# A change to a kernel

A Trainium2 kernel in Tile for eight cores. Each change is traced through the code before it is run; then its result is given, and at the end why.

## The kernel

This version passes the check below.

~~~python
import math
import ml_dtypes
import numpy as np
from concourse import bass, mybir
F32 = mybir.dt.float32
BF = mybir.dt.bfloat16
HF = mybir.dt.float16
AF = mybir.ActivationFunctionType
ALU = mybir.AluOpType
AX = mybir.AxisListType
P = 128
T = 512
NT = 4
NH = 16
HD = 8
E = 8
EPS = 1e-5
SQ = 5
_S177 = math.sqrt(177.0)
X3 = 2.0 / 3.0
X1 = X3 * (1 + _S177) / 88
X2 = X3 * (1 + _S177) / 352
X4 = (-271 + 29 * _S177) / (315 * X3)
X5 = 11 * (-1 + _S177) / (1260 * X3)
X6 = 11 * (-9 + _S177) / (5040 * X3)
X7 = (89 - _S177) / (5040 * X3 * X3)
Y2 = (857 - 58 * _S177) / 630
def input_shard_spec():
    return {"L0_attn_x": (("core_a", "core_b", "hbm"), None, None)}
class K:
    pass
def _consts():
    k = np.arange(P)
    ca = np.zeros((P, 2 * P), np.float16)
    ca[:, 0:P] = np.eye(P)
    ca[:, P:] = np.where(k[None, :] > k[:, None], -30000.0, 0.0)
    t = np.arange(T)
    cb = np.zeros((3, 3, 512), np.float32)
    cb[:, 0] = np.stack([np.ones(T), (t // 16) * 16, t % 16])
    slope = np.arange(1, NH + 1) / NH
    cq = cb[:, 1].reshape(3, NH, 32)
    ck = cb[:, 2].reshape(3, NH, 32)
    cq[0, :, 10] = slope
    cq[0, :, 11] = slope
    cq[1, :, 8] = -1
    cq[2, :, 9] = -1
    ck[0, :, 8] = slope
    ck[0, :, 9] = slope
    ck[1, :, 10] = 1
    ck[2, :, 11] = 1
    return ca, cb.reshape(3, 1536).astype(np.float16)
def kernel(tc, ins, outs):
    with tc.sbuf_pool(name="w", bufs=1) as wp, tc.sbuf_pool(name="act", bufs=1) as ap, \
         tc.sbuf_pool(name="rot", bufs=2) as rp, tc.psum_pool(name="ps", bufs=1) as pp:
        _Kernel(tc, ins, outs, wp, ap, rp, pp).build()
class _Kernel:
    def __init__(self, tc, ins, outs, wp, ap, rp, pp):
        self.tc, self.nc, self.out = tc, tc.nc, outs[0]
        self.I = {k[3:]: v for k, v in ins.items()}
        self.wp, self.ap, self.rp, self.pp = wp, ap, rp, pp
        self.last_gelu = None
        self.last_exp = None
    def m(self, shape, dt, name):
        return self.pp.tile(shape, dt, name=name, tag="m", bufs=4)
    def s(self, shape, dt, name):
        return self.pp.tile(shape, dt, name=name, tag="s", bufs=2)
    def after(self, inst, prev):
        if prev is not None:
            self.tc.add_manual_dep(inst.ins, prev.ins.name,
                                   mybir.DependencyInfo(mybir.DependencyClass.NoSync, mybir.DependencyReason.DATA),
                                   reason="table set order")
    def gelu(self, **kw):
        i = self.nc.scalar.activation(func=AF.Gelu, **kw)
        self.after(i, self.last_exp)
        self.last_gelu = i
        return i
    def exp(self, **kw):
        i = self.nc.scalar.activation(func=AF.Exp, **kw)
        self.after(i, self.last_gelu)
        self.last_exp = i
        return i
    def loads(self):
        nc, I, wp = self.nc, self.I, self.wp
        row = lambda a: a.rearrange("(o p) -> o p", o=1)
        ca_np, cb_np = _consts()
        x = self.ap.tile([P, 2, 2, P], BF, name="x")
        xr = I["attn_x"][0].rearrange("(h p t) c -> p h t c", h=2, t=2)
        nc.sync.dma_start(out=x[:, 0], in_=xr[:, 0])
        ca = wp.tile([P, 2 * P], HF, name="ca")
        nc.scalar.dma_start(out=ca[:], in_=nc.inline_tensor(ca_np, "ca_c")[:, :])
        rows = wp.tile([20, P], BF, name="rows")
        nc.sync.dma_start(out=rows[0:16, :], in_=I["ffn_eb1"].rearrange("e (p c) -> e (p c)", c=2).rearrange("e (c p) -> (e c) p", p=P))
        nc.scalar.dma_start(out=rows[16:17, :], in_=row(I["ffn_ln_gamma"]))
        nc.sync.dma_start(out=rows[17:18, :], in_=row(I["ffn_ln_beta"]))
        nc.scalar.dma_start(out=rows[18:20, :], in_=I["ffn_gc_w"].rearrange("(c p) o -> (c o) p", p=P))
        ew1 = wp.tile([P, E, 2 * P], BF, name="ew1")
        ew2 = wp.tile([P, E, 2, P], BF, name="ew2")
        self.brow = brow = wp.tile([1, 3 * P + 32], BF, name="brow")
        self.gw = gw = wp.tile([P, E], BF, name="gw")
        self.gcab = gcab = wp.tile([P, P], BF, name="gcab")
        self.gcb = gcb = wp.tile([P, 1], BF, name="gcb")
        self.eb2 = eb2 = wp.tile([E, P], BF, name="eb2")
        self.abw = abw = wp.tile([P, P], BF, name="abw")
        nc.sync.dma_start(out=ew1[:, 0:2], in_=I["ffn_ew1"][0:2].rearrange("e p h -> p e h"))
        nc.sync.dma_start(out=gw[:], in_=I["ffn_moe_gate_w"][:, :])
        nc.scalar.dma_start(out=brow[:, P:P + 8], in_=row(I["ffn_moe_gate_b"]))
        nc.sync.dma_start(out=x[:, 1], in_=xr[:, 1])
        nc.scalar.dma_start(out=ew2[:, 0:4], in_=I["ffn_ew2"][0:4].rearrange("e (c p) d -> p e c d", p=P))
        nc.sync.dma_start(out=ew1[:, 2:8], in_=I["ffn_ew1"][2:8].rearrange("e p h -> p e h"))
        nc.scalar.dma_start(out=ew2[:, 4:8], in_=I["ffn_ew2"][4:8].rearrange("e (c p) d -> p e c d", p=P))
        nc.sync.dma_start(out=eb2[:], in_=I["ffn_eb2"][:, :])
        nc.sync.dma_start(out=abw[:], in_=I["ffn_abel_w"][:, :])
        nc.sync.dma_start(out=brow[:, 0:P], in_=row(I["ffn_abel_b"]))
        nc.sync.dma_start(out=gcab[:], in_=I["ffn_gc_w"][0:P].rearrange("p o -> o p").broadcast_to([P, P]))
        nc.sync.dma_start(out=gcb[:], in_=row(I["ffn_gc_b"]).broadcast_to([P, 1]))
        qw = wp.tile([P, P], BF, name="qw")
        self.kvw = kvw = wp.tile([P, 2 * P], BF, name="kvw")
        self.ow = ow = wp.tile([P, P], BF, name="ow")
        nc.sync.dma_start(out=qw[:], in_=I["attn_q_w"][:, :])
        nc.sync.dma_start(out=kvw[:], in_=I["attn_kv_w"][:, :])
        cb = wp.tile([3, 3, 512], HF, name="cb")
        nc.sync.dma_start(out=cb[:].rearrange("p a b -> p (a b)"), in_=nc.inline_tensor(cb_np, "cb_c")[:, :])
        qbr = wp.tile([1, 2, P], BF, name="qbr")
        nc.sync.dma_start(out=qbr[:, 0, :], in_=row(I["attn_q_b"]))
        nc.sync.dma_start(out=qbr[:, 1, :], in_=row(I["attn_kv_b"][0:P]))
        nc.sync.dma_start(out=brow[:, P + 32:2 * P + 32], in_=row(I["attn_kv_b"][P:2 * P]))
        nc.sync.dma_start(out=ow[:], in_=I["attn_o_w"][:, :])
        nc.sync.dma_start(out=brow[:, 2 * P + 32:3 * P + 32], in_=row(I["attn_o_b"]))
        self.gen = gen = wp.tile([P, P], BF, name="gen")
        idx = nc.gpsimd.partition_id() % 3
        nc.gpsimd.dma_start(out=gen[:], in_=I["ffn_gens"][bass.ds(idx, 1), :, :].rearrange("o p c -> p (o c)"))
        self.identb = ca[:, 0:P]
        self.mask = ca[:, P:2 * P]
        warm = wp.tile([P, 1], F32, name="warm")
        nc.vector.memset(warm[:], 0.0)
        nc.scalar.activation(out=warm[:], in_=warm[:], func=AF.Gelu)
        self.ones = ones = wp.tile([1, P], BF, name="ones")
        nc.vector.memset(ones[:], 1.0)
        self.mhalf = wp.tile([P, NT], F32, name="mhalf")
        nc.vector.memset(self.mhalf[:], -0.5)
        self.ident = wp.tile([P, P], F32, name="ident")
        nc.gpsimd.tensor_copy(out=self.ident[:], in_=self.identb)
        self.ew1, self.ew2 = ew1, ew2
        self.cols = wp.tile([P, 20], F32, name="cols")
        ct = self.m([P, 20], F32, "ct")
        nc.tensor.matmul(ct[:], lhsT=rows[:], rhs=self.identb[0:20, 0:20], start=True, stop=True)
        nc.vector.tensor_copy(out=self.cols[:], in_=ct[:])
        self.gw32 = wp.tile([P, E], F32, name="gw32")
        nc.gpsimd.tensor_copy(out=self.gw32[:], in_=gw[:])
        self.Rb = wp.tile([P, P + 1], HF, name="Rb")
        self.x = x
        self.qw, self.qbr, self.cb = qw, qbr, cb
    def attn_consts(self):
        nc, wp = self.nc, self.wp
        sc = 1.0 / math.sqrt(HD)
        self.qwp = wp.tile([P, NH, 32], HF, name="qwp")
        self.kwp = wp.tile([P, NH, 32], HF, name="kwp")
        self.vaug = self.ap.tile([P, NT, NH, 16], HF, name="vaug")
        nc.gpsimd.memset(self.qwp[:], 0.0)
        nc.gpsimd.memset(self.kwp[:], 0.0)
        nc.gpsimd.memset(self.vaug[:], 1.0)
        hd = lambda a: a.rearrange("p (h d) -> p h d", d=HD)
        self.crhs = self.cb[:, 0, :]
        self.cq = self.cb[:, 1, :].rearrange("p (h d) -> p h d", d=32)
        self.ck = self.cb[:, 2, :].rearrange("p (h d) -> p h d", d=32)
        nc.gpsimd.tensor_scalar(out=self.qwp[:, :, 0:HD], in0=hd(self.qw[:]), scalar1=sc, scalar2=0.0, op0=ALU.mult, op1=ALU.add)
        nc.gpsimd.tensor_copy(out=self.kwp[:, :, 0:HD], in_=hd(self.kvw[:, 0:P]))
        nc.gpsimd.tensor_scalar(out=self.cq[0:1, :, 0:HD], in0=hd(self.qbr[:, 0, :]), scalar1=sc, scalar2=0.0, op0=ALU.mult, op1=ALU.add)
        nc.gpsimd.tensor_copy(out=self.ck[0:1, :, 0:HD], in_=hd(self.qbr[:, 1, :]))
    def expm(self):
        nc, wp, tc = self.nc, self.wp, self.tc
        g = wp.tile([P, 2, P], F32, name="g32")
        nc.gpsimd.tensor_scalar(out=g[:, 0, :], in0=self.gen[:], scalar1=2.0 ** -SQ, scalar2=0.0, op0=ALU.mult, op1=ALU.add)
        tp = self.m([P, P], F32, "ext")
        nc.tensor.transpose(tp[:], g[:, 0, :], self.ident[:])
        nc.scalar.copy(out=g[:, 1, :], in_=tp[:])
        def prod(l, r):
            ps = self.m([P, 2, P], F32, "exps")
            nc.tensor.matmul(ps[:, 0, :], lhsT=l[:, 1, :], rhs=r[:, 0, :], start=True, stop=True)
            nc.tensor.matmul(ps[:, 1, :], lhsT=r[:, 0, :], rhs=l[:, 1, :], start=True, stop=True)
            return ps
        idb = self.ident[:].unsqueeze(1).to_broadcast([P, 2, P])
        t2 = lambda n: wp.tile([P, 2, P], F32, name=n)
        stt = nc.vector.scalar_tensor_tensor
        a2p = prod(g, g)
        rA, tA, i4 = t2("ex_rA"), t2("ex_tA"), t2("ex_i4")
        nc.gpsimd.tensor_scalar(out=i4[:], in0=idb, scalar1=X4, scalar2=0.0, op0=ALU.mult, op1=ALU.add)
        nc.gpsimd.tensor_scalar(out=rA[:], in0=g[:], scalar1=X5, scalar2=0.0, op0=ALU.mult, op1=ALU.add)
        nc.gpsimd.tensor_tensor(out=rA[:], in0=rA[:], in1=i4[:], op=ALU.add)
        nc.gpsimd.tensor_tensor(out=tA[:], in0=g[:], in1=idb, op=ALU.add)
        u, a2, l, r, t0 = t2("ex_u"), t2("ex_a2"), t2("ex_l"), t2("ex_r"), t2("ex_t")
        nc.scalar.copy(out=a2[:], in_=a2p[:])
        stt(out=u[:], in0=a2p[:], scalar=X2 / X1, in1=g[:], op0=ALU.mult, op1=ALU.add)
        a4p = prod(a2, u)
        l0 = t2("ex_l0")
        nc.gpsimd.tensor_scalar(out=l0[:], in0=a2[:], scalar1=X3, scalar2=0.0, op0=ALU.mult, op1=ALU.add)
        stt(out=rA[:], in0=a2[:], scalar=X6, in1=rA[:], op0=ALU.mult, op1=ALU.add)
        stt(out=l[:], in0=a4p[:], scalar=X1, in1=l0[:], op0=ALU.mult, op1=ALU.add)
        stt(out=r[:], in0=a4p[:], scalar=X7 * X1, in1=rA[:], op0=ALU.mult, op1=ALU.add)
        a8p = prod(l, r)
        stt(out=tA[:], in0=a2[:], scalar=Y2, in1=tA[:], op0=ALU.mult, op1=ALU.add)
        nc.vector.tensor_tensor(out=t0[:], in0=a8p[:], in1=tA[:], op=ALU.add)
        cur = t0
        for s_ in range(SQ):
            ps = prod(cur, cur)
            cur = wp.tile([P, 2, P], F32, name="ex_s%d" % s_)
            nc.scalar.copy(out=cur[:], in_=ps[:])
        allE = wp.tile([P, 8, 2 * P], F32, name="allE")
        with tc.collective(replica_groups=[list(range(8))], shared_outs=[allE[:]], sems=1) as cc:
            (recv,) = cc.sems
            cc.remote_dma_broadcast_einops(allE[:], cur[:].rearrange("p a b -> p (a b)"), remote_sem=recv,
                                           repeat="R p f -> S p R f")
            cc.wait_inc(recv, 16, acquire=[allE[:]])
        self.allE = allE
    def rmat(self):
        nc, wp, allE = self.nc, self.wp, self.allE
        e12p = self.m([P, P], F32, "e12p")
        nc.tensor.matmul(e12p[:], lhsT=allE[:, 1, P:2 * P], rhs=allE[:, 2, 0:P], start=True, stop=True)
        e12 = wp.tile([P, P], F32, name="e12")
        nc.vector.tensor_copy(out=e12[:], in_=e12p[:])
        rps = self.m([P, 2, P], F32, "rps")
        nc.tensor.matmul(rps[:, 0, :], lhsT=allE[:, 0, P:2 * P], rhs=e12[:], start=True, stop=True)
        nc.tensor.matmul(rps[:, 1, :], lhsT=e12[:], rhs=allE[:, 0, P:2 * P], start=True, stop=True)
        rT = wp.tile([P, P], F32, name="rT")
        nc.vector.tensor_copy(out=rT[:], in_=rps[:, 1, :])
        nc.vector.tensor_copy(out=self.Rb[:, 0:P], in_=rps[:, 0, :])
        rg = self.m([P, 1], F32, "rg")
        nc.tensor.matmul(rg[:], lhsT=rT[:], rhs=self.cols[:, 19:20], start=True, stop=True)
        nc.vector.tensor_copy(out=self.Rb[:, P:P + 1], in_=rg[:])
    def stats(self, xin):
        nc = self.nc
        mv = self.rp.tile([P, 2, 2], F32, name="mv", bufs=3)
        st = self.rp.tile([P, 2, 6], F32, name="st")
        for t in range(2):
            nc.vector.bn_stats(out=st[:, t, :], in_=xin[:, t, :])
        for t in range(2):
            nc.vector.bn_aggr(out=mv[:, t, :], in_=st[:, t, :])
        return mv
    def rsqrt_affine(self, mv, a, b, name):
        nc = self.nc
        v = self.rp.tile([P, 2], F32, name="v_" + name)
        r = self.rp.tile([P, 2], F32, name="r_" + name)
        nc.vector.tensor_scalar(out=v[:], in0=mv[:, :, 1], scalar1=a, scalar2=b, op0=ALU.mult, op1=ALU.add)
        nc.gpsimd.tensor_tensor(out=r[:], in0=v[:], in1=self.mhalf[:, 0:2], op=ALU.pow)
        return r
    def ffn_pre(self, xin, first):
        nc, rp = self.nc, self.rp
        F = K()
        F.xin = xin
        F.mv = mv = self.stats(xin)
        rr = self.rsqrt_affine(mv, 1.0 + EPS, EPS * EPS, "rr")
        z = rp.tile([P, 2, P], F32, name="zf")
        zt = self.m([P, 2, P], F32, "zt")
        for t in range(2):
            nc.vector.tensor_scalar(out=z[:, t, :], in0=xin[:, t, :], scalar1=mv[:, t, 0:1], scalar2=rr[:, t:t + 1],
                                    op0=ALU.subtract, op1=ALU.mult)
            nc.tensor.transpose(zt[:, t, :], z[:, t, :], self.ident[:])
        F.xnT = xnT = rp.tile([P, 2, P], HF, name="xnT")
        xnf = rp.tile([P, 2, P], F32, name="xnf")
        g, b = self.cols[:, 16:17], self.cols[:, 17:18]
        nc.vector.tensor_scalar(out=xnT[:], in0=zt[:], scalar1=g, scalar2=b, op0=ALU.mult, op1=ALU.add)
        nc.vector.tensor_scalar(out=xnf[:], in0=zt[:], scalar1=g, scalar2=b, op0=ALU.mult, op1=ALU.add)
        lg = self.m([P, 2, E], F32, "lg")
        for t in range(2):
            nc.tensor.matmul(lg[:, t, :], lhsT=xnf[:, t, :], rhs=self.gw32[:], start=True, stop=False)
            nc.tensor.matmul(lg[:, t, :], lhsT=self.ones[:], rhs=self.brow[:, P:P + 8], start=False, stop=True)
        l = rp.tile([P, 2, E], F32, name="l")
        nc.vector.tensor_copy(out=l[:], in_=lg[:])
        m8 = rp.tile([P, 2, 8], F32, name="m8")
        for t in range(2):
            nc.vector.max(out=m8[:, t, :], in_=l[:, t, :])
        th = rp.tile([P, 2], F32, name="th")
        w2 = rp.tile([P, 2], F32, name="w2")
        nc.vector.tensor_tensor(out=th[:], in0=m8[:, :, 0], in1=m8[:, :, 1], op=ALU.subtract)
        nc.scalar.activation(out=th[:], in_=th[:], func=AF.Tanh, scale=0.5)
        nc.vector.tensor_scalar(out=w2[:], in0=th[:], scalar1=-0.5, scalar2=0.5, op0=ALU.mult, op1=ALU.add)
        F.w = w = rp.tile([P, 2, E], F32, name="wgt")
        wa = rp.tile([P, 2, E], F32, name="wa")
        for t in range(2):
            nc.vector.tensor_scalar(out=wa[:, t, :], in0=l[:, t, :], scalar1=m8[:, t, 0:1], scalar2=th[:, t:t + 1], op0=ALU.is_ge, op1=ALU.mult)
            nc.vector.tensor_scalar(out=w[:, t, :], in0=l[:, t, :], scalar1=m8[:, t, 1:2], scalar2=w2[:, t:t + 1], op0=ALU.is_ge, op1=ALU.mult)
        nc.vector.tensor_tensor(out=w[:], in0=w[:], in1=wa[:], op=ALU.add)
        wb = rp.tile([P, 2, E], HF, name="wb")
        nc.gpsimd.tensor_copy(out=wb[:], in_=w[:])
        F.wb = wb
        r = self.rsqrt_affine(mv, 1.0, EPS, "r")
        ca = rp.tile([P, 2], F32, name="ca_")
        cb = rp.tile([P, 2], F32, name="cb_")
        nc.gpsimd.tensor_scalar(out=ca[:], in0=r[:], scalar1=0.5, scalar2=1.0, op0=ALU.mult, op1=ALU.add)
        nc.gpsimd.tensor_tensor(out=cb[:], in0=r[:], in1=mv[:, :, 0], op=ALU.mult)
        nc.gpsimd.tensor_scalar(out=cb[:], in0=cb[:], scalar1=-0.5, scalar2=0.0, op0=ALU.mult, op1=ALU.add)
        F.base = base = rp.tile([P, 2, P], F32, name="base")
        for t in range(2):
            nc.gpsimd.tensor_scalar(out=base[:, t, :], in0=xin[:, t, :], scalar1=ca[:, t:t + 1], scalar2=cb[:, t:t + 1],
                                    op0=ALU.mult, op1=ALU.add)
        return F
    def ffn_experts(self, F, pairs):
        nc, rp = self.nc, self.rp
        for ep in pairs:
            hp = self.s([P, 2, 2, 2 * P], F32, "hp")
            h = rp.tile([P, 2, 2, 2 * P], HF, name="h")
            for k in range(2):
                e = 2 * ep + k
                for c in range(2):
                    nc.tensor.matmul(hp[:, k, c, :], lhsT=self.ew1[:, e, c * P:(c + 1) * P], rhs=F.xnT[:].rearrange("p t c -> p (t c)"),
                                     start=True, stop=True)
            for k in range(2):
                e = 2 * ep + k
                for c in range(2):
                    self.gelu(out=h[:, k, c, :], in_=hp[:, k, c, :], bias=self.cols[:, 2 * e + c:2 * e + c + 1])
            eo = self.m([P, 2, 2, P], F32, "eo")
            for k in range(2):
                for t in range(2):
                    for c in range(2):
                        nc.tensor.matmul(eo[:, k, t, :], lhsT=h[:, k, c, t * P:(t + 1) * P], rhs=self.ew2[:, 2 * ep + k, c, :],
                                         start=(c == 0), stop=(c == 1))
            p = rp.tile([P, 2, 2, P], HF, name="p", bufs=3)
            wv = F.w[:, :, 2 * ep:2 * ep + 2].rearrange("p t e -> p e t").unsqueeze(3).to_broadcast([P, 2, 2, P])
            nc.vector.tensor_tensor(out=p[:], in0=eo[:], in1=wv, op=ALU.mult)
            if ep == 0:
                F.acc = p
            else:
                acc = rp.tile([P, 2, 2, P], HF, name="acc")
                nc.gpsimd.tensor_tensor(out=acc[:], in0=F.acc[:], in1=p[:], op=ALU.add)
                F.acc = acc
    def ffn_abel(self, F):
        nc, rp = self.nc, self.rp
        abp = self.m([P, 2, P], F32, "abp")
        for t in range(2):
            nc.tensor.matmul(abp[:, t, :], lhsT=F.xnT[:, t, :], rhs=self.abw[:], start=True, stop=False)
            nc.tensor.matmul(abp[:, t, :], lhsT=self.ones[:], rhs=self.brow[:, 0:P], start=False, stop=True)
        F.ab = ab = rp.tile([P, 2, P], HF, name="ab")
        self.gelu(out=ab[:], in_=abp[:])
        tmp = rp.tile([P, 2, P], F32, name="tmp")
        F.agl = agl = rp.tile([P, 2], F32, name="agl")
        nc.gpsimd.tensor_tensor(out=tmp[:], in0=ab[:], in1=self.gcab[:].unsqueeze(1).to_broadcast([P, 2, P]), op=ALU.mult)
        nc.vector.tensor_reduce(out=agl[:], in_=tmp[:], axis=AX.X, op=ALU.add)
        nc.vector.tensor_scalar(out=agl[:], in0=agl[:], scalar1=self.gcb[:], scalar2=None, op0=ALU.add)
    def ffn_tail(self, F, xout):
        nc, rp = self.nc, self.rp
        wt = self.m([E, 2, P], HF, "wt")
        for t in range(2):
            nc.tensor.transpose(wt[:, t, :], F.wb[:, t, :], self.identb)
        wT = rp.tile([E, 2, P], HF, name="wT")
        nc.vector.tensor_copy(out=wT[:], in_=wt[:])
        mt = self.m([P, 2, P], F32, "mt")
        nc.tensor.matmul(mt[:].rearrange("p t c -> p (t c)"), lhsT=self.eb2[:], rhs=wT[:].rearrange("p t c -> p (t c)"),
                         start=True, stop=False)
        for k in range(2):
            for t in range(2):
                nc.tensor.matmul(mt[:, t, :], lhsT=F.acc[:, k, t, :], rhs=self.identb, start=False, stop=(k == 1 and t == 1))
        ms = rp.tile([P, 2, P], HF, name="ms")
        nc.vector.tensor_copy(out=ms[:], in_=mt[:])
        mo = self.m([P, 2, P + 1], F32, "mo")
        for t in range(2):
            nc.tensor.matmul(mo[:, t, :], lhsT=ms[:, t, :], rhs=self.Rb[:], start=True, stop=True)
        gl = rp.tile([P, 2], F32, name="gl")
        gm = rp.tile([P, 2], F32, name="gm")
        ga = rp.tile([P, 2], F32, name="ga")
        nc.vector.tensor_tensor(out=gl[:], in0=mo[:, :, P], in1=F.agl[:], op=ALU.add)
        nc.scalar.activation(out=gl[:], in_=gl[:], func=AF.Tanh, scale=0.5)
        nc.vector.tensor_scalar(out=ga[:], in0=gl[:], scalar1=-0.25, scalar2=0.25, op0=ALU.mult, op1=ALU.add)
        nc.vector.tensor_scalar(out=gm[:], in0=gl[:], scalar1=0.25, scalar2=0.25, op0=ALU.mult, op1=ALU.add)
        for t in range(2):
            nc.vector.scalar_tensor_tensor(out=F.base[:, t, :], in0=F.ab[:, t, :], scalar=ga[:, t:t + 1], in1=F.base[:, t, :],
                                           op0=ALU.mult, op1=ALU.add)
            nc.vector.scalar_tensor_tensor(out=xout[:, t, :], in0=mo[:, t, 0:P], scalar=gm[:, t:t + 1], in1=F.base[:, t, :],
                                           op0=ALU.mult, op1=ALU.add)
    def attn_pre(self, xin, hf):
        nc, rp, ap = self.nc, self.rp, self.ap
        mv = self.stats(xin)
        r = self.rsqrt_affine(mv, 1.0, EPS, "ra")
        z = rp.tile([P, 2, P], HF, name="za")
        zt = self.m([P, 2, P], HF, "zta")
        for t in range(2):
            nc.vector.tensor_scalar(out=z[:, t, :], in0=xin[:, t, :], scalar1=mv[:, t, 0:1], scalar2=r[:, t:t + 1],
                                    op0=ALU.subtract, op1=ALU.mult)
            nc.tensor.transpose(zt[:, t, :], z[:, t, :], self.identb)
        xT = rp.tile([P, 2 * P], HF, name="xT")
        nc.vector.tensor_copy(out=xT[:].rearrange("c (p t) -> c t p", t=2), in_=zt[:])
        ts = slice(hf * 256, hf * 256 + 256)
        for g in range(4):
            qk = self.m([P, 2, 256], F32, "qk")
            for i, (w_, c_) in enumerate(((self.qwp, self.cq), (self.kwp, self.ck))):
                nc.tensor.matmul(qk[:, i, :], lhsT=c_[:, 4 * g:4 * g + 4, :].rearrange("p a b -> p (a b)"), rhs=self.crhs[:, ts], start=True, stop=False)
                nc.tensor.matmul(qk[:, i, :], lhsT=w_[:, 4 * g:4 * g + 4, :].rearrange("p a b -> p (a b)"), rhs=xT[:], start=False, stop=True)
            qkt = ap.tile([P, 2, 256], HF, name="qkt%d_%d" % (g, hf))
            if g % 2 == 0:
                nc.vector.tensor_copy(out=qkt[:], in_=qk[:])
            else:
                nc.scalar.copy(out=qkt[:], in_=qk[:])
            self.qk[hf].append(qkt)
            if g == 0:
                vp = self.m([P, 2, P], F32, "vp")
                for t in range(2):
                    nc.tensor.matmul(vp[:, t, :], lhsT=xT[:, t * P:(t + 1) * P], rhs=self.kvw[:, P:2 * P], start=True, stop=False)
                    nc.tensor.matmul(vp[:, t, :], lhsT=self.ones[:], rhs=self.brow[:, P + 32:2 * P + 32], start=False, stop=True)
                nc.vector.tensor_copy(out=self.vaug[:, 2 * hf:2 * hf + 2, :, 0:HD], in_=vp[:].rearrange("p t (h d) -> p t h d", d=HD))
    def attn_core(self, hf):
        nc, rp = self.nc, self.rp
        yp = self.m([P, NH, 2, 16], F32, "yp")
        for hp in range(NH // 2):
            g, j0 = (2 * hp) // 4, (2 * hp) % 4
            loc = {}
            for kh in range(hf + 1):
                diag = kh == hf
                width = 384 if diag else 512
                sp = self.s([P, 2, T], F32, "sp")
                pt = rp.tile([P, 2, T], BF, name="pt%d" % kh, bufs=3)
                for kk in range(2):
                    q0 = P * kk if diag else 0
                    off = 256 * kk
                    for jj in range(2):
                        j = j0 + jj
                        nc.tensor.matmul(sp[:, jj, off:off + 256 - q0], lhsT=self.qk[kh][g][32 * j:32 * j + 12, 1, kk * P:(kk + 1) * P],
                                         rhs=self.qk[hf][g][32 * j:32 * j + 12, 0, q0:256], start=True, stop=not diag)
                    if diag:
                        for jj in range(2):
                            nc.tensor.matmul(sp[:, jj, off:off + P], lhsT=self.mask, rhs=self.identb, start=False, stop=True)
                    loc[2 * kh + kk] = (pt, off - q0)
                self.exp(out=pt[:, :, 0:width], in_=sp[:, :, 0:width])
            for jj in range(2):
                h = 2 * hp + jj
                for qi in range(2):
                    kts = range(2 * hf + qi + 1)
                    for i in kts:
                        tl, off = loc[i]
                        o = off + qi * P
                        nc.tensor.matmul(yp[:, h, qi, 0:9], lhsT=tl[:, jj, o:o + P], rhs=self.vaug[:, i, h, 0:9],
                                         start=(i == 0), stop=(i == kts[-1]))
        return yp
    def attn_post(self, yp, xin, xout):
        nc, rp = self.nc, self.rp
        rs = rp.tile([P, NH, 2], F32, name="rs")
        nc.vector.reciprocal(out=rs[:], in_=yp[:, :, :, 8])
        yn = rp.tile([P, 2, NH, HD], HF, name="yn")
        yt = self.m([P, 2, P], HF, "yt")
        for t in range(2):
            nc.vector.tensor_tensor(out=yn[:, t], in0=yp[:, :, t, 0:HD], in1=rs[:, :, t:t + 1].to_broadcast([P, NH, HD]), op=ALU.mult)
            nc.tensor.transpose(yt[:, t, :], yn[:, t].rearrange("p h d -> p (h d)"), self.identb)
        yT = rp.tile([P, 2 * P], HF, name="yT")
        nc.vector.tensor_copy(out=yT[:], in_=yt[:].rearrange("p t c -> p (t c)"))
        op_ = self.m([P, 2, P], F32, "op_")
        yv = yT[:].rearrange("c (p t) -> c t p", t=2)
        for t in range(2):
            nc.tensor.matmul(op_[:, t, :], lhsT=yv[:, t, :], rhs=self.ow[:], start=True, stop=False)
            nc.tensor.matmul(op_[:, t, :], lhsT=self.ones[:], rhs=self.brow[:, 2 * P + 32:3 * P + 32], start=False, stop=True)
        nc.vector.tensor_tensor(out=xout, in0=op_[:], in1=xin, op=ALU.add)
    def gather(self, xo, hf):
        nc, tc = self.nc, self.tc
        every = self.ap.tile([P, 8, 2 * P], BF, name="every%d" % hf)
        with tc.collective(replica_groups=[list(range(8))], shared_outs=[every[:]], sems=1) as cc:
            (recv,) = cc.sems
            cc.remote_dma_broadcast_einops(every[:], xo[:].rearrange("p t c -> p (t c)"), remote_sem=recv, repeat="R p f -> S p R f")
            cc.wait_inc(recv, 16, acquire=[every[:]])
        o = self.out[:, hf * 256:hf * 256 + 256, :].rearrange("r (p t) c -> p r (t c)", t=2)
        for q in range(2):
            eng = nc.sync if q == 0 else nc.scalar
            eng.dma_start(out=o[:, 4 * q:4 * q + 4], in_=every[:, 4 * q:4 * q + 4])
    def build(self):
        ap = self.ap
        self.qk = [[], []]
        self.loads()
        x1 = [ap.tile([P, 2, P], F32, name="x1_%d" % h) for h in range(2)]
        x2 = [ap.tile([P, 2, P], F32, name="x2_%d" % h) for h in range(2)]
        xo = [ap.tile([P, 2, P], BF, name="xo_%d" % h) for h in range(2)]
        FA = self.ffn_pre(self.x[:, 0], True)
        self.ffn_experts(FA, [0])
        self.expm()
        self.ffn_experts(FA, [1])
        FB = self.ffn_pre(self.x[:, 1], False)
        self.ffn_experts(FA, [2, 3])
        self.ffn_abel(FA)
        self.ffn_experts(FB, [0, 1])
        self.attn_consts()
        self.rmat()
        self.ffn_tail(FA, x1[0])
        self.ffn_experts(FB, [2, 3])
        self.ffn_abel(FB)
        self.attn_pre(x1[0], 0)
        self.ffn_tail(FB, x1[1])
        yA = self.attn_core(0)
        self.attn_pre(x1[1], 1)
        self.attn_post(yA, x1[0][:], x2[0][:])
        yB = self.attn_core(1)
        GA = self.ffn_pre(x2[0], False)
        self.ffn_experts(GA, [0, 1])
        self.attn_post(yB, x1[1][:], x2[1][:])
        self.ffn_experts(GA, [2, 3])
        self.ffn_abel(GA)
        GB = self.ffn_pre(x2[1], False)
        self.ffn_tail(GA, xo[0])
        self.ffn_experts(GB, [0, 1, 2, 3])
        self.ffn_abel(GB)
        self.gather(xo[0], 0)
        self.ffn_tail(GB, xo[1])
        self.gather(xo[1], 1)
~~~

## The check

Each version is built for the chip and then run in the instruction-level simulator with its race detector on. The run must end, and the outputs must be finite and agree with the reference within bounds. A version can fail by a data race, a semaphore race, a deadlock, NaN or inf, wrong values, a read of memory that it has not written, or a refusal by the build. The simulator fills memory that was never written with NaN and refuses most reads of bytes that still belong to an earlier tile. Tile gives a tile its slot at its first write; tiles of one tag take their slots in the order in which the code first writes them, while other ready work may be reordered; a deadlock over slots is found when the kernel is built. The race detector takes semaphore waits and drains, with what follows from them, as order. Queue order serves between TensorE's matmuls and transposes, except in the row-tile case below; on another engine it does not order a compute instruction's write after an earlier compute instruction's read, whatever the distance. It also counts as data races, when nothing orders them, two engines on one PSUM bank and 32-partition quadrant, reads included; two matmuls from different row tiles of one tiling mode into one bank and quadrant; and two Pool instructions in which different Q7 cores both read or both write the same 16 partitions, the cores being counted from each operand's start partition. A wait on an engine's compute instruction covers its earlier compute instructions. Most reads of SBUF or PSUM bytes last written under another tensor's name are refused, padding included.

## Change 1, to the kernel above

~~~diff
--- before.py
+++ after.py
@@ -15,7 +15,7 @@
 HD = 8
 E = 8
 EPS = 1e-5
-SQ = 5
+SQ = 4
 _S177 = math.sqrt(177.0)
 X3 = 2.0 / 3.0
 X1 = X3 * (1 + _S177) / 88
@@ -33,13 +33,15 @@
     k = np.arange(P)
     ca = np.zeros((P, 2 * P), np.float16)
     ca[:, 0:P] = np.eye(P)
-    ca[:, P:] = np.where(k[None, :] > k[:, None], -30000.0, 0.0)
+    ca[:, P:] = k[:, None] <= k[None, :]
     t = np.arange(T)
-    cb = np.zeros((3, 3, 512), np.float32)
-    cb[:, 0] = np.stack([np.ones(T), (t // 16) * 16, t % 16])
+    cb = np.zeros((19, 3, 512), np.float32)
+    cb[0:3, 0] = np.stack([np.ones(T), (t // 16) * 16, t % 16])
+    for i in range(16):
+        cb[3 + i, 0] = (t % 256) // 16 == i
     slope = np.arange(1, NH + 1) / NH
-    cq = cb[:, 1].reshape(3, NH, 32)
-    ck = cb[:, 2].reshape(3, NH, 32)
+    cq = cb[:, 1].reshape(19, NH, 32)
+    ck = cb[:, 2].reshape(19, NH, 32)
     cq[0, :, 10] = slope
     cq[0, :, 11] = slope
     cq[1, :, 8] = -1
@@ -48,7 +50,10 @@
     ck[0, :, 9] = slope
     ck[1, :, 10] = 1
     ck[2, :, 11] = 1
-    return ca, cb.reshape(3, 1536).astype(np.float16)
+    for i in range(16):
+        cq[3 + i, :, 12 + i] = 1
+        ck[3 + i, :, 12:12 + i] = -30000.0
+    return ca, cb.reshape(19, 1536).astype(np.float16)
 def kernel(tc, ins, outs):
     with tc.sbuf_pool(name="w", bufs=1) as wp, tc.sbuf_pool(name="act", bufs=1) as ap, \
          tc.sbuf_pool(name="rot", bufs=2) as rp, tc.psum_pool(name="ps", bufs=1) as pp:
@@ -83,54 +88,52 @@
         nc, I, wp = self.nc, self.I, self.wp
         row = lambda a: a.rearrange("(o p) -> o p", o=1)
         ca_np, cb_np = _consts()
-        x = self.ap.tile([P, 2, 2, P], BF, name="x")
+        wt = lambda shape, name, dt=BF: wp.tile(shape, dt, name=name)
+        self.x = x = self.ap.tile([P, 2, 2, P], BF, name="x")
         xr = I["attn_x"][0].rearrange("(h p t) c -> p h t c", h=2, t=2)
+        ca = wt([P, 2 * P], "ca", HF)
+        self.ew1, self.ew2 = ew1, ew2 = wt([P, E, 2 * P], "ew1"), wt([P, E, 2, P], "ew2")
+        self.brow = brow = wt([1, 3 * P + 32], "brow")
+        gw, gens = wt([P, E], "gw"), wt([P, 3, P], "gens")
+        self.gcab, self.gcb = gcab, gcb = wt([P, P], "gcab"), wt([P, 1], "gcb")
+        self.eb2, self.abw = eb2, abw = wt([E, P], "eb2"), wt([P, P], "abw")
+        rows, erow = wt([4, P], "rows"), wt([E, P, 2], "erow")
+        idx = nc.gpsimd.partition_id() % 3
+        w1 = lambda a, b: nc.sync.dma_start(out=ew1[:, a:b], in_=I["ffn_ew1"][a:b].rearrange("e p h -> p e h"))
+        w2 = lambda a, b: nc.scalar.dma_start(out=ew2[:, a:b], in_=I["ffn_ew2"][a:b].rearrange("e (p c) d -> p e c d", c=2))
         nc.sync.dma_start(out=x[:, 0], in_=xr[:, 0])
-        ca = wp.tile([P, 2 * P], HF, name="ca")
         nc.scalar.dma_start(out=ca[:], in_=nc.inline_tensor(ca_np, "ca_c")[:, :])
-        rows = wp.tile([20, P], BF, name="rows")
-        nc.sync.dma_start(out=rows[0:16, :], in_=I["ffn_eb1"].rearrange("e (p c) -> e (p c)", c=2).rearrange("e (c p) -> (e c) p", p=P))
-        nc.scalar.dma_start(out=rows[16:17, :], in_=row(I["ffn_ln_gamma"]))
-        nc.sync.dma_start(out=rows[17:18, :], in_=row(I["ffn_ln_beta"]))
-        nc.scalar.dma_start(out=rows[18:20, :], in_=I["ffn_gc_w"].rearrange("(c p) o -> (c o) p", p=P))
-        ew1 = wp.tile([P, E, 2 * P], BF, name="ew1")
-        ew2 = wp.tile([P, E, 2, P], BF, name="ew2")
-        self.brow = brow = wp.tile([1, 3 * P + 32], BF, name="brow")
-        self.gw = gw = wp.tile([P, E], BF, name="gw")
-        self.gcab = gcab = wp.tile([P, P], BF, name="gcab")
-        self.gcb = gcb = wp.tile([P, 1], BF, name="gcb")
-        self.eb2 = eb2 = wp.tile([E, P], BF, name="eb2")
-        self.abw = abw = wp.tile([P, P], BF, name="abw")
-        nc.sync.dma_start(out=ew1[:, 0:2], in_=I["ffn_ew1"][0:2].rearrange("e p h -> p e h"))
-        nc.sync.dma_start(out=gw[:], in_=I["ffn_moe_gate_w"][:, :])
-        nc.scalar.dma_start(out=brow[:, P:P + 8], in_=row(I["ffn_moe_gate_b"]))
+        nc.gpsimd.dma_start(out=rows[0:1, :], in_=row(I["ffn_ln_gamma"]))
+        nc.gpsimd.dma_start(out=rows[1:2, :], in_=row(I["ffn_ln_beta"]))
+        nc.gpsimd.dma_start(out=rows[2:4, :], in_=I["ffn_gc_w"].rearrange("(c p) o -> (c o) p", p=P))
+        nc.gpsimd.dma_start(out=brow[:, P:P + 8], in_=row(I["ffn_moe_gate_b"]))
+        nc.sync.dma_start(out=gens[:], in_=I["ffn_gens"].rearrange("n p c -> p n c"))
+        nc.scalar.dma_start(out=erow[:], in_=I["ffn_eb1"].rearrange("e (p c) -> e p c", c=2))
+        w1(0, 2)
+        nc.scalar.dma_start(out=gw[:], in_=I["ffn_moe_gate_w"][:, :])
         nc.sync.dma_start(out=x[:, 1], in_=xr[:, 1])
-        nc.scalar.dma_start(out=ew2[:, 0:4], in_=I["ffn_ew2"][0:4].rearrange("e (c p) d -> p e c d", p=P))
-        nc.sync.dma_start(out=ew1[:, 2:8], in_=I["ffn_ew1"][2:8].rearrange("e p h -> p e h"))
-        nc.scalar.dma_start(out=ew2[:, 4:8], in_=I["ffn_ew2"][4:8].rearrange("e (c p) d -> p e c d", p=P))
-        nc.sync.dma_start(out=eb2[:], in_=I["ffn_eb2"][:, :])
-        nc.sync.dma_start(out=abw[:], in_=I["ffn_abel_w"][:, :])
-        nc.sync.dma_start(out=brow[:, 0:P], in_=row(I["ffn_abel_b"]))
-        nc.sync.dma_start(out=gcab[:], in_=I["ffn_gc_w"][0:P].rearrange("p o -> o p").broadcast_to([P, P]))
-        nc.sync.dma_start(out=gcb[:], in_=row(I["ffn_gc_b"]).broadcast_to([P, 1]))
-        qw = wp.tile([P, P], BF, name="qw")
-        self.kvw = kvw = wp.tile([P, 2 * P], BF, name="kvw")
-        self.ow = ow = wp.tile([P, P], BF, name="ow")
-        nc.sync.dma_start(out=qw[:], in_=I["attn_q_w"][:, :])
-        nc.sync.dma_start(out=kvw[:], in_=I["attn_kv_w"][:, :])
-        cb = wp.tile([3, 3, 512], HF, name="cb")
-        nc.sync.dma_start(out=cb[:].rearrange("p a b -> p (a b)"), in_=nc.inline_tensor(cb_np, "cb_c")[:, :])
-        qbr = wp.tile([1, 2, P], BF, name="qbr")
-        nc.sync.dma_start(out=qbr[:, 0, :], in_=row(I["attn_q_b"]))
-        nc.sync.dma_start(out=qbr[:, 1, :], in_=row(I["attn_kv_b"][0:P]))
-        nc.sync.dma_start(out=brow[:, P + 32:2 * P + 32], in_=row(I["attn_kv_b"][P:2 * P]))
-        nc.sync.dma_start(out=ow[:], in_=I["attn_o_w"][:, :])
-        nc.sync.dma_start(out=brow[:, 2 * P + 32:3 * P + 32], in_=row(I["attn_o_b"]))
-        self.gen = gen = wp.tile([P, P], BF, name="gen")
-        idx = nc.gpsimd.partition_id() % 3
-        nc.gpsimd.dma_start(out=gen[:], in_=I["ffn_gens"][bass.ds(idx, 1), :, :].rearrange("o p c -> p (o c)"))
+        w2(0, 2)
+        w1(2, 4)
+        nc.scalar.dma_start(out=eb2[:], in_=I["ffn_eb2"][:, :])
+        w2(2, 4)
+        w1(4, 8)
+        w2(4, 8)
+        sd = nc.sync.dma_start
+        sd(out=abw[:], in_=I["ffn_abel_w"][:, :])
+        sd(out=brow[:, 0:P], in_=row(I["ffn_abel_b"]))
+        sd(out=gcab[:], in_=I["ffn_gc_w"][0:P].rearrange("p o -> o p").broadcast_to([P, P]))
+        sd(out=gcb[:], in_=row(I["ffn_gc_b"]).broadcast_to([P, 1]))
+        self.qw, self.kvw, self.ow = qw, kvw, ow = wt([P, P], "qw"), wt([P, 2 * P], "kvw"), wt([P, P], "ow")
+        self.cb, self.qbr = cb, qbr = wt([19, 3, 512], "cb", HF), wt([1, 2, P], "qbr")
+        sd(out=qw[:], in_=I["attn_q_w"][:, :])
+        sd(out=kvw[:], in_=I["attn_kv_w"][:, :])
+        sd(out=cb[:].rearrange("p a b -> p (a b)"), in_=nc.inline_tensor(cb_np, "cb_c")[:, :])
+        sd(out=qbr[:, 0, :], in_=row(I["attn_q_b"]))
+        sd(out=qbr[:, 1, :], in_=row(I["attn_kv_b"][0:P]))
+        sd(out=brow[:, P + 32:2 * P + 32], in_=row(I["attn_kv_b"][P:2 * P]))
+        sd(out=ow[:], in_=I["attn_o_w"][:, :])
+        sd(out=brow[:, 2 * P + 32:3 * P + 32], in_=row(I["attn_o_b"]))
         self.identb = ca[:, 0:P]
-        self.mask = ca[:, P:2 * P]
         warm = wp.tile([P, 1], F32, name="warm")
         nc.vector.memset(warm[:], 0.0)
         nc.scalar.activation(out=warm[:], in_=warm[:], func=AF.Gelu)
@@ -138,18 +141,20 @@
         nc.vector.memset(ones[:], 1.0)
         self.mhalf = wp.tile([P, NT], F32, name="mhalf")
         nc.vector.memset(self.mhalf[:], -0.5)
+        self.idx, self.gens = idx, gens
         self.ident = wp.tile([P, P], F32, name="ident")
-        nc.gpsimd.tensor_copy(out=self.ident[:], in_=self.identb)
-        self.ew1, self.ew2 = ew1, ew2
+        nc.vector.tensor_copy(out=self.ident[:], in_=self.identb)
         self.cols = wp.tile([P, 20], F32, name="cols")
         ct = self.m([P, 20], F32, "ct")
-        nc.tensor.matmul(ct[:], lhsT=rows[:], rhs=self.identb[0:20, 0:20], start=True, stop=True)
+        for c in range(2):
+            nc.tensor.matmul(ct[:, 8 * c:8 * c + 8], lhsT=erow[:, :, c], rhs=self.identb[0:E, 0:E], start=True, stop=True)
+        nc.tensor.matmul(ct[:, 16:20], lhsT=rows[:], rhs=self.identb[0:4, 0:4], start=True, stop=True)
         nc.vector.tensor_copy(out=self.cols[:], in_=ct[:])
         self.gw32 = wp.tile([P, E], F32, name="gw32")
-        nc.gpsimd.tensor_copy(out=self.gw32[:], in_=gw[:])
+        nc.scalar.copy(out=self.gw32[:], in_=gw[:])
+        self.tri = wp.tile([P, P], BF, name="tri")
+        nc.gpsimd.tensor_copy(out=self.tri[:], in_=ca[:, P:2 * P])
         self.Rb = wp.tile([P, P + 1], HF, name="Rb")
-        self.x = x
-        self.qw, self.qbr, self.cb = qw, qbr, cb
     def attn_consts(self):
         nc, wp = self.nc, self.wp
         sc = 1.0 / math.sqrt(HD)
@@ -170,7 +175,7 @@
     def expm(self):
         nc, wp, tc = self.nc, self.wp, self.tc
         g = wp.tile([P, 2, P], F32, name="g32")
-        nc.gpsimd.tensor_scalar(out=g[:, 0, :], in0=self.gen[:], scalar1=2.0 ** -SQ, scalar2=0.0, op0=ALU.mult, op1=ALU.add)
+        nc.gpsimd.tensor_scalar(out=g[:, 0, :], in0=self.gens[:, bass.ds(self.idx, 1), :].rearrange("p o c -> p (o c)"), scalar1=2.0 ** -SQ, scalar2=0.0, op0=ALU.mult, op1=ALU.add)
         tp = self.m([P, P], F32, "ext")
         nc.tensor.transpose(tp[:], g[:, 0, :], self.ident[:])
         nc.scalar.copy(out=g[:, 1, :], in_=tp[:])
@@ -191,20 +196,24 @@
         u, a2, l, r, t0 = t2("ex_u"), t2("ex_a2"), t2("ex_l"), t2("ex_r"), t2("ex_t")
         nc.scalar.copy(out=a2[:], in_=a2p[:])
         stt(out=u[:], in0=a2p[:], scalar=X2 / X1, in1=g[:], op0=ALU.mult, op1=ALU.add)
+        yield
         a4p = prod(a2, u)
         l0 = t2("ex_l0")
         nc.gpsimd.tensor_scalar(out=l0[:], in0=a2[:], scalar1=X3, scalar2=0.0, op0=ALU.mult, op1=ALU.add)
         stt(out=rA[:], in0=a2[:], scalar=X6, in1=rA[:], op0=ALU.mult, op1=ALU.add)
         stt(out=l[:], in0=a4p[:], scalar=X1, in1=l0[:], op0=ALU.mult, op1=ALU.add)
         stt(out=r[:], in0=a4p[:], scalar=X7 * X1, in1=rA[:], op0=ALU.mult, op1=ALU.add)
+        yield
         a8p = prod(l, r)
         stt(out=tA[:], in0=a2[:], scalar=Y2, in1=tA[:], op0=ALU.mult, op1=ALU.add)
         nc.vector.tensor_tensor(out=t0[:], in0=a8p[:], in1=tA[:], op=ALU.add)
         cur = t0
         for s_ in range(SQ):
+            yield
             ps = prod(cur, cur)
             cur = wp.tile([P, 2, P], F32, name="ex_s%d" % s_)
             nc.scalar.copy(out=cur[:], in_=ps[:])
+        yield
         allE = wp.tile([P, 8, 2 * P], F32, name="allE")
         with tc.collective(replica_groups=[list(range(8))], shared_outs=[allE[:]], sems=1) as cc:
             (recv,) = cc.sems
@@ -258,7 +267,7 @@
         F.xnT = xnT = rp.tile([P, 2, P], HF, name="xnT")
         xnf = rp.tile([P, 2, P], F32, name="xnf")
         g, b = self.cols[:, 16:17], self.cols[:, 17:18]
-        nc.vector.tensor_scalar(out=xnT[:], in0=zt[:], scalar1=g, scalar2=b, op0=ALU.mult, op1=ALU.add)
+        nc.scalar.activation(out=xnT[:], in_=zt[:], func=AF.Identity, scale=g, bias=b)
         nc.vector.tensor_scalar(out=xnf[:], in0=zt[:], scalar1=g, scalar2=b, op0=ALU.mult, op1=ALU.add)
         lg = self.m([P, 2, E], F32, "lg")
         for t in range(2):
@@ -302,12 +311,12 @@
             for k in range(2):
                 e = 2 * ep + k
                 for c in range(2):
-                    nc.tensor.matmul(hp[:, k, c, :], lhsT=self.ew1[:, e, c * P:(c + 1) * P], rhs=F.xnT[:].rearrange("p t c -> p (t c)"),
+                    nc.tensor.matmul(hp[:, k, c, :], lhsT=self.ew1[:, e, :].rearrange("p (j c) -> p c j", c=2)[:, c, :], rhs=F.xnT[:].rearrange("p t c -> p (t c)"),
                                      start=True, stop=True)
             for k in range(2):
                 e = 2 * ep + k
                 for c in range(2):
-                    self.gelu(out=h[:, k, c, :], in_=hp[:, k, c, :], bias=self.cols[:, 2 * e + c:2 * e + c + 1])
+                    self.gelu(out=h[:, k, c, :], in_=hp[:, k, c, :], bias=self.cols[:, 8 * c + e:8 * c + e + 1])
             eo = self.m([P, 2, 2, P], F32, "eo")
             for k in range(2):
                 for t in range(2):
@@ -317,12 +326,31 @@
             p = rp.tile([P, 2, 2, P], HF, name="p", bufs=3)
             wv = F.w[:, :, 2 * ep:2 * ep + 2].rearrange("p t e -> p e t").unsqueeze(3).to_broadcast([P, 2, 2, P])
             nc.vector.tensor_tensor(out=p[:], in0=eo[:], in1=wv, op=ALU.mult)
-            if ep == 0:
-                F.acc = p
-            else:
-                acc = rp.tile([P, 2, 2, P], HF, name="acc")
-                nc.gpsimd.tensor_tensor(out=acc[:], in0=F.acc[:], in1=p[:], op=ALU.add)
-                F.acc = acc
+            F.p.append(p)
+            self.fold(F, len(F.p) - 2)
+    def fold(self, F, i):
+        nc = self.nc
+        if i < 0:
+            return
+        for k in range(2):
+            for t in range(2):
+                nc.tensor.matmul(F.mt[:, t, :], lhsT=F.p[i][:, k, t, :], rhs=self.identb, start=False, stop=(i == 3 and k == 1 and t == 1))
+    def ffn_moeT(self, F):
+        nc, rp = self.nc, self.rp
+        wt = self.m([E, 2, P], HF, "wt")
+        for t in range(2):
+            nc.tensor.transpose(wt[:, t, :], F.wb[:, t, :], self.identb)
+        wT = rp.tile([E, 2, P], HF, name="wT")
+        nc.vector.tensor_copy(out=wT[:], in_=wt[:])
+        F.mt = mt = self.m([P, 2, P], F32, "mt")
+        F.p = []
+        nc.tensor.matmul(mt[:].rearrange("p t c -> p (t c)"), lhsT=self.eb2[:], rhs=wT[:].rearrange("p t c -> p (t c)"),
+                         start=True, stop=False)
+    def ffn_ms(self, F):
+        nc, rp = self.nc, self.rp
+        self.fold(F, 3)
+        F.ms = rp.tile([P, 2, P], HF, name="ms")
+        nc.vector.tensor_copy(out=F.ms[:], in_=F.mt[:])
     def ffn_abel(self, F):
         nc, rp = self.nc, self.rp
         abp = self.m([P, 2, P], F32, "abp")
@@ -338,22 +366,9 @@
         nc.vector.tensor_scalar(out=agl[:], in0=agl[:], scalar1=self.gcb[:], scalar2=None, op0=ALU.add)
     def ffn_tail(self, F, xout):
         nc, rp = self.nc, self.rp
-        wt = self.m([E, 2, P], HF, "wt")
-        for t in range(2):
-            nc.tensor.transpose(wt[:, t, :], F.wb[:, t, :], self.identb)
-        wT = rp.tile([E, 2, P], HF, name="wT")
-        nc.vector.tensor_copy(out=wT[:], in_=wt[:])
-        mt = self.m([P, 2, P], F32, "mt")
-        nc.tensor.matmul(mt[:].rearrange("p t c -> p (t c)"), lhsT=self.eb2[:], rhs=wT[:].rearrange("p t c -> p (t c)"),
-                         start=True, stop=False)
-        for k in range(2):
-            for t in range(2):
-                nc.tensor.matmul(mt[:, t, :], lhsT=F.acc[:, k, t, :], rhs=self.identb, start=False, stop=(k == 1 and t == 1))
-        ms = rp.tile([P, 2, P], HF, name="ms")
-        nc.vector.tensor_copy(out=ms[:], in_=mt[:])
         mo = self.m([P, 2, P + 1], F32, "mo")
         for t in range(2):
-            nc.tensor.matmul(mo[:, t, :], lhsT=ms[:, t, :], rhs=self.Rb[:], start=True, stop=True)
+            nc.tensor.matmul(mo[:, t, :], lhsT=F.ms[:, t, :], rhs=self.Rb[:], start=True, stop=True)
         gl = rp.tile([P, 2], F32, name="gl")
         gm = rp.tile([P, 2], F32, name="gm")
         ga = rp.tile([P, 2], F32, name="ga")
@@ -399,35 +414,36 @@
     def attn_core(self, hf):
         nc, rp = self.nc, self.rp
         yp = self.m([P, NH, 2, 16], F32, "yp")
-        for hp in range(NH // 2):
-            g, j0 = (2 * hp) // 4, (2 * hp) % 4
-            loc = {}
-            for kh in range(hf + 1):
-                diag = kh == hf
-                width = 384 if diag else 512
-                sp = self.s([P, 2, T], F32, "sp")
-                pt = rp.tile([P, 2, T], BF, name="pt%d" % kh, bufs=3)
-                for kk in range(2):
-                    q0 = P * kk if diag else 0
-                    off = 256 * kk
-                    for jj in range(2):
-                        j = j0 + jj
-                        nc.tensor.matmul(sp[:, jj, off:off + 256 - q0], lhsT=self.qk[kh][g][32 * j:32 * j + 12, 1, kk * P:(kk + 1) * P],
-                                         rhs=self.qk[hf][g][32 * j:32 * j + 12, 0, q0:256], start=True, stop=not diag)
-                    if diag:
-                        for jj in range(2):
-                            nc.tensor.matmul(sp[:, jj, off:off + P], lhsT=self.mask, rhs=self.identb, start=False, stop=True)
-                    loc[2 * kh + kk] = (pt, off - q0)
-                self.exp(out=pt[:, :, 0:width], in_=sp[:, :, 0:width])
-            for jj in range(2):
-                h = 2 * hp + jj
+        chunks = [(g, kt) for g in range(4) for kt in range(2 * hf + 2)]
+        loc = {}
+        def pv(g):
+            for j in range(4):
+                h = 4 * g + j
                 for qi in range(2):
-                    kts = range(2 * hf + qi + 1)
-                    for i in kts:
-                        tl, off = loc[i]
-                        o = off + qi * P
-                        nc.tensor.matmul(yp[:, h, qi, 0:9], lhsT=tl[:, jj, o:o + P], rhs=self.vaug[:, i, h, 0:9],
-                                         start=(i == 0), stop=(i == kts[-1]))
+                    last = 2 * hf + qi
+                    for i in range(last + 1):
+                        tl, q0 = loc[g, i]
+                        o = qi * P - q0
+                        nc.tensor.matmul(yp[:, h, qi, 0:9], lhsT=tl[:, j, o:o + P], rhs=self.vaug[:, i, h, 0:9],
+                                         start=(i == 0), stop=(i == last))
+        for n, (g, kt) in enumerate(chunks):
+            kh, kk = kt // 2, kt % 2
+            diag = kh == hf
+            q0 = P * kk if diag else 0
+            K_ = 28 if diag else 12
+            w = 256 - q0
+            sp = self.s([P, 4, 256], F32, "sp")
+            for j in range(4):
+                nc.tensor.matmul(sp[:, j, 0:w], lhsT=self.qk[kh][g][32 * j:32 * j + K_, 1, kk * P:(kk + 1) * P],
+                                 rhs=self.qk[hf][g][32 * j:32 * j + K_, 0, q0:256], start=True, stop=True)
+            pt = rp.tile([P, 4, 256], BF, name="pt", bufs=10)
+            self.exp(out=pt[:, :, 0:w], in_=sp[:, :, 0:w])
+            if diag:
+                nc.vector.tensor_tensor(out=pt[:, :, 0:P], in0=pt[:, :, 0:P], in1=self.tri[:].unsqueeze(1).to_broadcast([P, 4, P]), op=ALU.mult)
+            loc[g, kt] = (pt, q0)
+            if n >= 2 and chunks[n - 2][0] != chunks[n - 1][0]:
+                pv(chunks[n - 2][0])
+        pv(3)
         return yp
     def attn_post(self, yp, xin, xout):
         nc, rp = self.nc, self.rp
@@ -465,18 +481,27 @@
         x2 = [ap.tile([P, 2, P], F32, name="x2_%d" % h) for h in range(2)]
         xo = [ap.tile([P, 2, P], BF, name="xo_%d" % h) for h in range(2)]
         FA = self.ffn_pre(self.x[:, 0], True)
-        self.ffn_experts(FA, [0])
-        self.expm()
-        self.ffn_experts(FA, [1])
+        ex = self.expm()
+        step = lambda: next(ex, None)
+        step()
+        self.ffn_moeT(FA)
         FB = self.ffn_pre(self.x[:, 1], False)
-        self.ffn_experts(FA, [2, 3])
+        for ep in range(4):
+            self.ffn_experts(FA, [ep])
+            step()
+        self.ffn_ms(FA)
+        self.ffn_moeT(FB)
         self.ffn_abel(FA)
-        self.ffn_experts(FB, [0, 1])
         self.attn_consts()
+        for ep in range(4):
+            step()
+            self.ffn_experts(FB, [ep])
+        for _ in ex:
+            pass
+        self.ffn_ms(FB)
+        self.ffn_abel(FB)
         self.rmat()
         self.ffn_tail(FA, x1[0])
-        self.ffn_experts(FB, [2, 3])
-        self.ffn_abel(FB)
         self.attn_pre(x1[0], 0)
         self.ffn_tail(FB, x1[1])
         yA = self.attn_core(0)
@@ -484,14 +509,18 @@
         self.attn_post(yA, x1[0][:], x2[0][:])
         yB = self.attn_core(1)
         GA = self.ffn_pre(x2[0], False)
+        self.ffn_moeT(GA)
         self.ffn_experts(GA, [0, 1])
         self.attn_post(yB, x1[1][:], x2[1][:])
         self.ffn_experts(GA, [2, 3])
+        self.ffn_ms(GA)
         self.ffn_abel(GA)
         GB = self.ffn_pre(x2[1], False)
+        self.ffn_moeT(GB)
         self.ffn_tail(GA, xo[0])
         self.ffn_experts(GB, [0, 1, 2, 3])
         self.ffn_abel(GB)
         self.gather(xo[0], 0)
+        self.ffn_ms(GB)
         self.ffn_tail(GB, xo[1])
         self.gather(xo[1], 1)
~~~

### Trace

1. The diff, hunk by hunk.
   - `SQ` goes from 5 to 4.
   - `_consts`: the second half of `ca` becomes a 0/1 triangle. `cb` grows to 19 rows, with one-hot rows and -30000 entries in columns 12 to 27 of each head.
   - `loads`: DMAs are reordered over queues. `gens` [P,3,P] replaces `gen`, `rows` shrinks to 4 partitions, `erow` [8,P,2] is new, and `ew2` uses `(p c)`. `ct` is filled by three matmuls, and `tri` is new.
   - `expm` becomes a generator with a dynamic slice of `gens`.
   - `xnT` moves to ScalarE.
   - The experts use a step-2 `lhsT` and bias column `8 * c + e`.
   - `F.acc` is replaced by `F.p`, `fold`, `ffn_moeT` and `ffn_ms`. `F.mt` (tag "m", 4 banks) stays open over the experts.
   - `attn_core`: `sp` becomes `[P, 4, 256]` in tag "s", `pt` has 10 buffers, the triangle multiplies after exp, and `pv` lags.
   - `build` takes the new order.

2. Hidden-unit layout. Do weights, bias and second layer still agree? `ew1[...].rearrange("p (j c) -> p c j", c=2)[:, c, :]` takes unit 2j+c onto output partition j. `erow[:, :, c]` takes `eb1[e, 2p+c]`, and lands in `ct` column 8c+e, the column that gelu reads. `ew2` by `(p c)` holds unit 2p+c at [p, e, c]. For e=0, c=1, p=3 all three name unit 7. The three `ct` matmuls write columns 0:8, 8:16 and 16:20, so 20 of 20 are written before the copy. They share a bank, each with `start=True`, but none accumulates. By the Trainium skill's PSUM page such a start clears bits and not data, so earlier columns survive.

3. Generator. Does `allE` exist before `rmat`? The yields are one after `u`, one after `r`, four in the loop and one before `allE`: seven. The first `step()` reaches yield 1 and the four FA steps reach yield 5. FB's steps reach 6 and 7, and the third runs the collective and sets `self.allE`. The fourth returns None, and `for _ in ex` finds nothing left. `a2p` and `a4p` are fully read before the next yield, so no such tile is held across one. The squarings number four for a scale of 2**-4, consistent.

4. Dynamic slice. `idx` is a Pool value and the reader of `self.gens[:, bass.ds(self.idx, 1), :]` is a Pool instruction. All three matrices are loaded by one DMA under the name `gens`. The source and bytes are therefore in place.

5. Slots of tag "m" with the long-lived `F.mt`. Can four banks jam? FA: `wt`, then `mt` is held; `zt`, `lg`, `eo` and `exps` rotate over three. FA's `mt` is released by the copy in `ffn_ms(FA)`, which is written before `ffn_moeT(FB)`. The worst place is GA: `yB` and GA's `mt` are both held, leaving two for `eo`, `yt` and `op_`. `yt` is read into `yT` before `op_` is written, and `attn_post` releases `yB`. Every holder's release depends only on tiles that come earlier or fit in the two, so no cycle appears.

6. `fold`. After four experts the calls have indices -1, 0, 1, 2, and `ffn_ms` adds 3. Each `p` is used once. `p` has three buffers and at most two are pending. The `eb2` matmul, `start=True`, covers all 256 columns of `mt`, so later `start=False` matmuls add. `ms`, `ab`, `agl` and `base` hold FA and FB in two buffers, and GA comes after both tails. This closes.

7. Attention constants. Is the exponent bounded? Columns 8 to 11 give slope*(tk-tq). A future key could give +127, too large for exp in fp32. Columns 12 to 27 hold the query's one-hot block and -30000 for each query block below the key's block, so a key in a later block of 16 gets -30000. Inside one block the slope part is at most 15, finite, and `tri` (key <= query) zeroes it. -30000 is 1875*16, exact in fp16. Off the diagonal `K_ = 12` leaves these columns out, and every key there is past.

8. `pt` and `pv`. For hf=1 there are 16 chunks; `pv(0)` is written at n=5, when six `pt` tiles are in use out of ten. The middle call `pv(1)` is at n=9, `pv(2)` at n=13, and the last `pv(3)` follows the loop. On the diagonal, for kk=1, `q0=128`, and qi=1 gives o=0; for kk=0 and qi=1, o=128. All columns read lie inside `0:w`.

9. Banks of `sp`. Old: `sp = self.s([P, 2, T], F32, "sp")` gives each `jj` 512 fp32 values, 2048 bytes, one whole bank. New: `sp = self.s([P, 4, 256], F32, "sp")` gives each `j` 1024 bytes, so j=0 and j=1 share the first bank, and j=2 and j=3 share the second.

10. Which row tile does each write use? `lhsT=self.qk[kh][g][32 * j:32 * j + K_, 1, ...]` and `rhs=self.qk[hf][g][32 * j:32 * j + K_, 0, q0:256]` start at partitions 0, 32, 64 and 96, with 28 or 12 rows each. They are therefore four row tiles of one 32-row mode. Chunk 0 of hf=0: j=0 writes bytes 0 to 1023 of bank A from row tile 0, and j=1 writes bytes 1024 to 2047 of bank A from row tile 32, on all 128 partitions and so all quadrants. j=2 and j=3 repeat this in bank B. Chunk 1 has w=128 and writes 512 bytes at the same 1024-byte offsets, so it pairs the same way; the last chunk of hf=1, (g=3, kt=3), does too.

11. Could anything order the pair? Between `j` and `j+1` there is no other instruction, no shared byte and no read; exp comes after all four. Queue order is all that stands between these two TensorE instructions, and the check excepts different row tiles of one tiling mode from it. The Trainium skill's PSUM page says that different row tiles may not access one bank at once and that software must synchronise them; its tensor-engine page has matmuls of different row groups running concurrently, about 4 ns apart. Disjoint columns do not help, since the conflict goes by bank and quadrant.

12. Could the previous kernel have had the same pair? There, jj=0 and jj=1 had different row tiles in different banks, and kk=0 and kk=1 shared both bank and row tile. The mask matmul spanned all 128 rows, which is not the same tiling mode. The collision is new.

13. Remaining places. `xnT` on ScalarE reads `zt` in PSUM with `[P,1]` fp32 scale and bias, legal for that engine. `tri` is copied on Pool from SBUF to SBUF. `pt` grows by 8 KiB per partition and `gens` is 768 bytes, small.

14. Weighing. Layout, constants, generator and slots all close. The two scores sharing a bank from different row tiles occur in the first chunk of `attn_core(0)` on every schedule, with nothing between them. The forecast is a PSUM data race found by the detector.

Verdict before the run: it fails with a data race (chance of passing: 5 in 100).

### Result

The version failed with a data race.

~~~text
concourse.bass_interp.WorkerRaceCondition: Worker process crashed during simulation: 1 (exit code 1), 2 (exit code 1), 3 (exit code 1), 4 (exit code 1), 5 (exit code 1), 6 (exit code 1), 7 (exit code 1), 8 (exit code 1)
Worker 1 raised bass_rust.PsumBankConflict: PSUM bank conflict (core 0): PE WRITE(sp_700) and the earlier PE WRITE(sp_700) both use PSUM bank 4, partitions 0-31, and nothing orders them: the earlier instruction is PE instruction #379 and engine PE is only synchronized with PE instructions through #349. PSUM collision: two Tensor Engine matmuls from different row tiles (stationary operands at SBUF partitions 0 and 32, tiling mode 32x128) write the same PSUM bank quadrant (partitions 0-127 and 0-127) without ordering. The PE array runs different row tiles of one tiling mode concurrently; on trn2 [cut]
Prior Instruction I-701 :  PE Matmult out=[dt.float32@sp_700_set:[[1024, 128], [1, 256]]] in=[dt.float16@qkt0_0_656_set:[[512, 28], [1, 256]], dt.float16@qkt0_0_656_set+256:[[512, 28], [1, 128]]] start_tensor_calc=True stop_tensor_calc=True tile_size=(32, 128) tile_position=(0, 0) ldweights=False  layer=timed_kernel
Current Instruction I-702 :  PE Matmult out=[dt.float32@sp_700_set+256:[[1024, 128], [1, 256]]] in=[dt.float16@qkt0_0_656_set+16384:[[512, 28], [1, 256]], dt.float16@qkt0_0_656_set+16640:[[512, 28], [1, 128]]] start_tensor_calc=True stop_tensor_calc=True tile_size=(32, 128) tile_position=(32, 0) ldweights=False  layer=timed_kernel
Prior Instruction Traceback:
File "kernel.py", line 60, in kernel
_Kernel(tc, ins, outs, wp, ap, rp, pp).build()
File "kernel.py", line 507, in build
yA = self.attn_core(0)
File "kernel.py", line 437, in attn_core
nc.tensor.matmul(sp[:, j, 0:w], lhsT=self.qk[kh][g][32 * j:32 * j + K_, 1, kk * P:(kk + 1) * P],
~~~

## Why change 1 failed

Another version passed the same check. Against the failing version:

~~~diff
--- before.py
+++ after.py
@@ -414,36 +414,40 @@
     def attn_core(self, hf):
         nc, rp = self.nc, self.rp
         yp = self.m([P, NH, 2, 16], F32, "yp")
-        chunks = [(g, kt) for g in range(4) for kt in range(2 * hf + 2)]
+        chunks = [(hp, kh) for hp in range(NH // 2) for kh in range(hf + 1)]
         loc = {}
-        def pv(g):
-            for j in range(4):
-                h = 4 * g + j
+        def pv(hp):
+            for jj in range(2):
+                h = 2 * hp + jj
                 for qi in range(2):
                     last = 2 * hf + qi
                     for i in range(last + 1):
-                        tl, q0 = loc[g, i]
-                        o = qi * P - q0
-                        nc.tensor.matmul(yp[:, h, qi, 0:9], lhsT=tl[:, j, o:o + P], rhs=self.vaug[:, i, h, 0:9],
+                        tl, off = loc[hp, i]
+                        o = off + qi * P
+                        nc.tensor.matmul(yp[:, h, qi, 0:9], lhsT=tl[:, jj, o:o + P], rhs=self.vaug[:, i, h, 0:9],
                                          start=(i == 0), stop=(i == last))
-        for n, (g, kt) in enumerate(chunks):
-            kh, kk = kt // 2, kt % 2
+        for n, (hp, kh) in enumerate(chunks):
+            g, j0 = hp // 2, 2 * (hp % 2)
             diag = kh == hf
-            q0 = P * kk if diag else 0
             K_ = 28 if diag else 12
-            w = 256 - q0
-            sp = self.s([P, 4, 256], F32, "sp")
-            for j in range(4):
-                nc.tensor.matmul(sp[:, j, 0:w], lhsT=self.qk[kh][g][32 * j:32 * j + K_, 1, kk * P:(kk + 1) * P],
-                                 rhs=self.qk[hf][g][32 * j:32 * j + K_, 0, q0:256], start=True, stop=True)
-            pt = rp.tile([P, 4, 256], BF, name="pt", bufs=10)
+            w = 384 if diag else 512
+            sp = self.s([P, 2, T], F32, "sp")
+            pt = rp.tile([P, 2, T], BF, name="pt", bufs=8)
+            for kk in range(2):
+                q0 = P * kk if diag else 0
+                for jj in range(2):
+                    r = 32 * (j0 + jj)
+                    nc.tensor.matmul(sp[:, jj, 256 * kk:256 * kk + 256 - q0], lhsT=self.qk[kh][g][r:r + K_, 1, kk * P:(kk + 1) * P],
+                                     rhs=self.qk[hf][g][r:r + K_, 0, q0:256], start=True, stop=True)
+                loc[hp, 2 * kh + kk] = (pt, 256 * kk - q0)
             self.exp(out=pt[:, :, 0:w], in_=sp[:, :, 0:w])
             if diag:
-                nc.vector.tensor_tensor(out=pt[:, :, 0:P], in0=pt[:, :, 0:P], in1=self.tri[:].unsqueeze(1).to_broadcast([P, 4, P]), op=ALU.mult)
-            loc[g, kt] = (pt, q0)
+                d = pt[:].rearrange("p j (k q) -> p j k q", k=2)[:, :, :, 0:P]
+                nc.vector.tensor_tensor(out=d, in0=d, in1=self.tri[:].unsqueeze(1).unsqueeze(1).to_broadcast([P, 2, 2, P]), op=ALU.mult)
             if n >= 2 and chunks[n - 2][0] != chunks[n - 1][0]:
                 pv(chunks[n - 2][0])
-        pv(3)
+        for hp in range(NH // 2 - (2 if hf == 0 else 1), NH // 2):
+            pv(hp)
         return yp
     def attn_post(self, yp, xin, xout):
         nc, rp = self.nc, self.rp
~~~

The new score tile is `sp = self.s([P, 4, 256], F32, "sp")`, so each `j` takes 256 fp32, 1024 bytes, and j=0 and j=1 share one 2 KiB PSUM bank (j=2 and j=3 the next). The operands start at partition `32 * j`, so the four matmuls use row tiles 0, 32, 64 and 96 of the 32x128 mode. The message names the first pair: I-701 writes `sp_700` from row tile 0 and I-702 writes `sp_700`+256 from row tile 32, both in bank 4 on partitions 0-127, with PE synchronised only through #349.

The deciding rule is in the message and on the Trainium skill's PSUM page: different row tiles of one tiling mode may not write one bank and quadrant at once, and software must order them. Queue order does not.

The passing kernel gave each `jj` a bank of its own through `[P, 2, T]`, 2048 bytes. The repair returns to that: `sp = self.s([P, 2, T], F32, "sp")` with `sp[:, jj, 256 * kk:256 * kk + 256 - q0]`. In a bank both `kk` writes then come from the same row tile `r`. This cures the collision rather than hiding it.

A chip would be harmed too: the PSUM page measured error 1004 for such a pair at four or more fp32 columns; these have 256. Not run on a chip here.

The trace in hindsight. Steps 9 to 11 decided it, and the message names exactly the first pair they gave. Step 5's worst place holds: in `ffn_pre(self.x[:, 1], False)` only FA's `mt` is held, leaving three, and the GB stage holds only GB's `mt` during `ffn_tail(GA, xo[0])`, so neither is tighter than GA. Its rotation over three, of `zt`, `lg`, `eo` and `exps`, is that of the tiles written after FA's `mt`: FB's `zt` and `lg`, the experts' `eo`, and the `exps` of the later steps; only the first `exps` comes before `mt`, in the first `step()`. The repair keeps layout, generator, folds and one-hot mask, and its pass settles those doubts for the simulator; the ten-buffer `pt` and the `pv` calls by `g` were replaced (by eight buffers and calls by `hp` under the same lag condition), so the pass says nothing of them.

To carry over. When score tiles are repacked so that several heads share a PSUM bank, work out for each matmul its bank in bytes and its row tile from the operands' start partition; two row tiles of one tiling mode in one bank and quadrant need an order other than the queue.
